# A change to a kernel

A Trainium2 kernel in raw Bass. Each change is traced through the code before it is run; then its result is given, and at the end why.

## The inputs

The reference program's inputs, by name, type and shape:

~~~text
x: float32 [32, 128, 128]
itok_B_0_8: int32 [32]
fside_Bx8_0: float32 [32, 8]
condB_sharedgateprob: float32 [32]
L0_cond_W1: float32 [10, 128, 32]
L0_cond_b1: float32 [10, 32]
L0_cond_W2: float32 [10, 32, 128]
L0_cond_b2: float32 [10, 128]
L0_cond_gamma: float32 [10, 128]
L0_cond_beta: float32 [10, 128]
L0_attn_W_in: float32 [4, 512, 128]
L0_attn_conv_w: float32 [4, 256, 4]
L0_attn_conv_b: float32 [4, 256]
L0_attn_W_x: float32 [4, 40, 256]
L0_attn_W_dt: float32 [4, 256, 8]
L0_attn_b_dt: float32 [4, 256]
L0_attn_A_log: float32 [4, 256, 16]
L0_attn_Dp: float32 [4, 256]
L0_attn_W_out: float32 [4, 128, 256]
L0_attn_ln_w: float32 [4, 128]
L0_attn_ln_b: float32 [4, 128]
L0_cond2_Wg: float32 [8, 128, 512]
L0_cond2_Wu: float32 [8, 128, 512]
L0_cond2_Wd: float32 [8, 512, 128]
L0_cond2_Sg: float32 [128, 512]
L0_cond2_Su: float32 [128, 512]
L0_cond2_Sd: float32 [512, 128]
L0_ffn_wg: float32 [128, 8]
L0_ffn_w_gate: float32 [8, 128, 512]
L0_ffn_w_down: float32 [8, 512, 128]
~~~

## The kernel

This version passes the check below. Parts that the changes do not touch are left out, as marked.

~~~python
import concourse.bass as bass
from concourse import mybir
from contextlib import ExitStack
NSEQ, T, D = 32, 128, 128
NL, DI, NS, NTAP = 4, 256, 16, 4
DTR = 8
NX = 2 * NS + DTR
G = 4
NG = NSEQ // G
TOK = G * T
NH = DI // 128
NIT = NL * NG
ADP, NLANG = 32, 10
NE, F, NF = 8, 512, 4
NE1 = NE + 1
# ... lines 16 to 19 left out
CR = 8
NDA, NHB, NGB, NDB = 4, 4, 4, 2
NK = NS // 2
NSTEP = NH * NK
ROUND = NG // 2
NPR = NS // 4
NST = NE1 * NF
# ... lines 27 to 32 stand in the diff
NXW = 3
# ... lines 34 to 52 stand in the diff
f32, bf16, i32, u32 = mybir.dt.float32, mybir.dt.bfloat16, mybir.dt.int32, mybir.dt.uint32
ALU, ACT, AX = mybir.AluOpType, mybir.ActivationFunctionType, mybir.AxisListType
ds = bass.ds
def setup_phase(nc, A, K, M):
    ctx = ExitStack()
    with ctx:
        def sb(name, shape, dt=f32):
            return ctx.enter_context(nc.sbuf_tensor(name, shape, dt))
        def sem(name):
            return ctx.enter_context(nc.semaphore(name))
# ... lines 63 to 74 left out
        rstd = sb("ad_rstd", [128, G])
# ... lines 76 to 80 left out
        psT = ctx.enter_context(nc.psum_tensor("ad_psT", [128, 512], f32))
# ... lines 82 to 84 left out
        cst, tapped, kept, xTd, xTc, hTd, hTc, summed = (sem(n) for n in ("cst", "tapped", "kept", "xTd", "xTc", "hTd", "hTc", "summed"))
# ... lines 86 to 158 left out
                        pool.tensor_scalar(diags[:, l, c, :], K["ident"][:, :], M["par"][:, l, 6 + c:7 + c], None, ALU.mult)
# ... lines 160 to 226 left out
                        ins = dve.scalar_tensor_tensor(out=K["h_res"][:, ds(g * G + q, 1), :].rearrange("p o d -> p (o d)"), in0=nrm[:, q, :], scalar=rstd[:, q:q + 1], in1=gb[p][:, q, 1, :], op0=ALU.mult, op1=ALU.add)
# ... lines 228 to 235 left out
def psw_uses():
    order = [("T", 0)] + [(what, 0) for what in PRE] + [("T", 1), ("x0", 1)]
    for i in range(NIT):
        for k in sorted(PE_AT):
            for what in PE_AT[k]:
                t = i + AHEAD[what]
                if 0 <= t < NIT:
                    order.append((what, t))
# ... lines 244 to 252 stand in the diff
    return s if i < RING0 else (s % NPR if (i - RING0) % 2 == 0 else NPR - 1 - s % NPR)
def spreads():
    held, last, count, plan = {}, {}, {}, []
    for i in range(NIT):
        for k in range(NSTEP):
# ... lines 258 to 266 left out
def wave_phase(nc, A, K, M, out):
    ctx = ExitStack()
    with ctx:
        def sb(name, shape, dt=f32):
            return ctx.enter_context(nc.sbuf_tensor(name, shape, dt))
        def ps(name, shape):
            return ctx.enter_context(nc.psum_tensor(name, shape, f32))
        def sem(name):
            return ctx.enter_context(nc.semaphore("m_" + name))
        wo, par, negA, xnT = (M[n] for n in ("wo", "par", "negA", "xnT"))
        h_res, ident, wbc = K["h_res"], K["ident"], K["wbc"]
# ... lines 278 to 283 left out
        stats = sb("stats", [128, G, 6])
# ... lines 285 to 291 stand in the diff
        soft = sb("soft", [128, NH, TOK])
        dtu = sb("dtu", [128, NH, TOK])
        xd = sb("xd", [64, TOK])
        yg = [sb(f"yg{p}", [128, NH, TOK]) for p in range(2)]
# ... lines 296 to 302 stand in the diff
        Bhi, Chi = (late[:, 2 * NPR * b:2 * NPR * (b + 1), :].rearrange("p (n s) t -> p n s t", s=2) for b in range(2))
        sg = late[:, 0:NSLG, :]
        xw = late[:, NSLG:NSLG + NXW, :]
        xin = late[:, NSLG + NXW, :].rearrange("p (q d) -> p q d", q=G)
        fwg, fwu = fw[:, 0:NXW, :], fw[:, NXW:2 * NXW, :]
        fwd = fw[:, 2 * NXW:3 * NXW, :].rearrange("p e (t d) -> p e t d", t=NF)
# ... lines 309 to 311 left out
        psG, psU = dB[1][:, 0, :], dB[1][:, 1, :]
        psT = [ps(f"psT{c}", [128, TOK]) for c in range(NH)]
        psD = psT[1]
# ... lines 315 to 318 left out
        (wcur_ld, wready, wfree, dbu, da, scan, prod, half, red, stat, moments, rs1, rs2, rstd_ok, centred, skipped, par_ok, kept_ok, exp_ok, ln_ok, dt_ok, dtu_ok, placed, silu_ok,
         ycopied, ygated, gave, moved, cleared, zero, zeroed, x_ld, x1_ok, x_st, gated, gfree, sg_ok, scaled, upped, acted, downed, sum_ok) = (sem(n) for n in names)
        b_ld, c_ld = ([sem(f"{n}_ld{j}") for j in range(NS // 2)] for n in "bc")
        g_ld, ud_ld = ([sem(f"{n}_ld{j}") for j in range(NXW)] for n in ("fg", "fud"))
# ... lines 323 to 338 left out
        def at_least(eng, sm, v):
            if v > 0:
                eng.wait_ge(sm, v)
# ... lines 342 to 351 left out
        with nc.Block() as block:
            @block.sync
            def _(sp):
# ... lines 355 to 379 left out
                def load_x(d):
                    if d == 0:
                        sp.wait_ge(prod, NSTEP * RING0)
                    at_least(sp, x1_ok, d)
                    sp.dma_start(xin, A["x"][G * d:G * (d + 1)].rearrange("b t d -> t b d")).then_inc(x_ld, 16)
# ... lines 385 to 387 left out
                def load_gate(a):
                    e = a % NE1
                    if a < NXW:
                        sp.wait_ge(moved, helped(NSTEP * NIT))
                        sp.wait_ge(zeroed, 16 * 2 * NE)
                    else:
                        sp.wait_ge(gated, use_g(NF * (a - NXW) + NF - 1) + 1)
                    sp.dma_start(fwg[:, a % NXW, :], A["Wg"][e] if e < NE else A["Sg"]).then_inc(g_ld[a % NXW], 16)
                def load_updown(a):
                    e = a % NE1
                    at_least(sp, downed, NF * (a - NXW + 1))
                    sp.dma_start(fwu[:, a % NXW, :], A["Wu"][e] if e < NE else A["Su"]).then_inc(ud_ld[a % NXW], 16)
                    sp.dma_start(fwd[:, a % NXW, :, :], (A["Wd"][e] if e < NE else A["Sd"]).rearrange("(t p) d -> p t d", p=128)).then_inc(ud_ld[a % NXW], 16)
# ... lines 401 to 406 left out
                for i in range(NIT):
                    for k in range(NSTEP):
                        if i + 1 < NIT and k == 9:
# ... lines 410 to 412 left out
                        if k == 10 and i + 2 < NIT:
                            weights(i + 2)
# ... lines 415 to 429 stand in the diff
                    pe.wait_ge(centred, t + 1)
                    at_least(pe, wfree, W["T", t])
                    for q in range(G):
                        ins = pe.transpose(psW[:, q * T:(q + 1) * T], xc[:, q, :], ident[:, :])
# ... lines 434 to 462 left out
                def project(t):
                    pe.wait_ge(ygated, NH * (t + 1))
                    pe.wait_ge(wfree, W["outT", t])
                    for c in range(NH):
                        ins = pe.matmul(psW[:, :], lhsT=wo[:, layer(t) * NH + c, :], rhs=yg[t % 2][:, c, :], start=(c == 0), stop=(c == NH - 1))
                    ins.then_inc(wready, 1)
                def turn_back(t):
                    pe.wait_ge(wfree, W["out", t])
                    pe.matmul(psW[:, :], lhsT=ident[:, :], rhs=flat(group(t)), start=True, stop=False)
                    for q in range(G):
                        ins = pe.matmul(psW[:, q * T:(q + 1) * T], lhsT=yg[t % 2][:, 0, q * T:(q + 1) * T], rhs=ident[:, :], start=False, stop=(q == G - 1))
                    ins.then_inc(wready, 1)
                def transpose_x(d):
                    pe.wait_ge(x1_ok, d + 1)
                    if d == 0:
                        pe.wait_ge(scan, NSTEP * (FIRST - 1))
                    at_least(pe, gfree, use_t(d))
                    for q in range(G):
                        ins = pe.transpose(psG[:, q * T:(q + 1) * T], h_res[:, G * d + q, :], ident[:, :])
                    ins.then_inc(gated, 1)
                def gate(n):
                    e, f = expert(n)
                    if f == 0:
                        pe.wait_ge(g_ld[e % NXW], 16 * (n // (NF * NXW) + 1))
                    pe.wait_ge(gfree, use_g(n))
                    pe.matmul(psG, lhsT=fwg[:, e % NXW, f * 128:(f + 1) * 128], rhs=flat(n // NST), start=True, stop=True).then_inc(gated, 1)
                def up(n):
                    e, f = expert(n)
                    if f == 0:
                        pe.wait_ge(ud_ld[e % NXW], 32 * (n // (NF * NXW) + 1))
                        pe.wait_ge(scaled, n // NF + 1)
                    at_least(pe, acted, n)
                    pe.matmul(psU, lhsT=fwu[:, e % NXW, f * 128:(f + 1) * 128], rhs=xw[:, e % NXW, :], start=True, stop=True).then_inc(upped, 1)
                def down(n):
                    e, f = expert(n)
# ... lines 498 to 504 stand in the diff
                        if not 0 <= t < NIT:
# ... lines 506 to 508 left out
                        if what == "outT":
                            project(t)
# ... lines 511 to 518 left out
                pre(1, "x0")
                for i in range(NIT):
# ... lines 521 to 541 stand in the diff
                    act.wait_ge(rstd_ok, t + 1)
                    if t > 0:
                        act.wait_ge(wready, W["T", t - 1] + 1)
                    for q in range(G):
                        ins = act.activation(xc[:, q, :], h_res[:, group(t) * G + q, :], ACT.Identity, scale=rstd[:, q:q + 1], bias=nmr[:, q:q + 1])
                    ins.then_inc(centred, 1)
                def pre(t, what):
                    c, p, lay = int(what[-1] == "1"), t % 2, layer(t)
                    if what == "params":
# ... lines 551 to 554 left out
                        act.activation(Acur[p][:, :], negA[:, lay, :], ACT.Copy).then_inc(par_ok, 1)
                        act.wait_ge(par_ok, t + 1)
                    if what == "norm":
                        act.wait_ge(wready, W["T", t] + 1)
                        act.activation(xnT[:, :, NTAP - 1:NTAP - 1 + T], psW[:, :].rearrange("p (q t) -> p q t", q=G), ACT.Identity,
                                       scale=parc[:, 0:1], bias=parc[:, 1:2]).then_inc(wfree, 1)
# ... lines 561 to 628 left out
                def place_gate(n):
                    act.wait_ge(gated, use_g(n) + 1)
                    if n == 0:
                        act.wait_ge(prod, NSTEP * RING0)
                    at_least(act, downed, n + 1 - NSLG)
                    act.activation(sg[:, n % NSLG, :], psG, ACT.Copy).then_inc(gfree, 1)
                def silu_gates(v):
                    act.wait_ge(gfree, use_g(NB * v + NB - 1) + 1)
                    lo = NB * v % NSLG
                    for a, b in ((lo, min(lo + NB, NSLG)), (0, lo + NB - NSLG)):
                        if b > a:
                            ins = act.activation(sg[:, a:b, :], sg[:, a:b, :], ACT.Silu)
                    ins.then_inc(sg_ok, 1)
                def place_sum(d):
                    act.wait_ge(downed, NST * (d + 1))
                    act.activation(flat(d), psD[:, :], ACT.Copy).then_inc(sum_ok, 1)
# ... lines 645 to 649 left out
                for i in range(NIT):
                    for k in range(NSTEP):
                        if k > 0 and assisted(i, k - 1):
# ... lines 653 to 665 stand in the diff
                                place_delta(i - 1)
                            if what == "added" and i > 0:
                                added(i - 1)
                            if what == "sums1" and i > 0:
# ... lines 670 to 672 left out
                            if what == "dtu1" and i < RING0:
# ... lines 674 to 676 left out
                            if what == "turn0" and i >= RING0:
                                place_dtu(i, 0)
# ... lines 679 to 688 stand in the diff
                    ins = dve.memset(dA[b][:, :, :, 0:1], 0.0)
                ins.then_inc(cleared, 1)
                dve.wait_ge(cleared, 1)
                def input_term(i, k):
                    n, c, s = NSTEP * i + k, k // NK, pair(i, k)
# ... lines 694 to 700 left out
                    dve.tensor_tensor(dB[b][:, :, :], (psT[c] if i < RING0 else psT[0])[:, :].unsqueeze(1).broadcast_to([128, 2, TOK]), tile(Blo, Bhi, slot(i, s)), ALU.mult).then_inc(dbu, 1)
# ... lines 702 to 725 left out
                def act_product(n):
                    dve.wait_ge(sg_ok, n // NB + 1)
                    dve.wait_ge(upped, n + 1)
                    dve.tensor_tensor(sg[:, n % NSLG, :], sg[:, n % NSLG, :], psU, ALU.mult).then_inc(acted, 1)
                for t in range(2):
                    statistics(t)
                for i in range(NIT):
                    for k in range(NSTEP):
                        if k == 6 and i + 2 < NIT:
                            statistics(i + 2)
                        input_term(i, k)
# ... lines 737 to 742 stand in the diff
                pool.wait_ge(zero, 1)
                pool.memset(zrow.rearrange("p (n d) -> p n d", d=RW)[:, :, D:D + 1], FAR).then_inc(zero, 1)
                def deviation(t):
# ... lines 746 to 750 left out
                    pool.tensor_tensor(rstd[:, :], vare[:, :], K["nhalf"][:, :], ALU.pow).then_inc(rs2, 1)
                    pool.wait_ge(rs2, t + 1)
                    pool.tensor_tensor(nmr[:, :], negm[:, :], rstd[:, :], ALU.mult).then_inc(rstd_ok, 1)
# ... lines 754 to 770 left out
                def weigh_states(i, k):
# ... lines 772 to 776 left out
                    if i >= FIRST and k in PAIRED:
                        ins.then_inc(half, 1)
                        pool.wait_ge(half, len(PAIRED) * (i - FIRST) + PAIRED.index(k) + 1)
                        ins = pool.tensor_tensor(gg[k % NGB][:, 0, :], gg[k % NGB][:, 0, :], gg[k % NGB][:, 1, :], ALU.add)
                    ins.then_inc(prod, 1)
                def add_x(d):
                    pool.wait_ge(x_ld, 16 * (d + 1))
                    pool.wait_ge(wfree, W["out", NL * ROUND - ROUND + d] + 1)
                    pool.tensor_tensor(residents(d), residents(d), xin, ALU.add).then_inc(x1_ok, 1)
                def scale(a):
                    d, e = a // NE1, a % NE1
                    pool.wait_ge(gfree, use_t(d) + 1)
                    at_least(pool, upped, NF * (a - NXW + 1))
                    pool.tensor_tensor(xw[:, e % NXW, :].rearrange("p (q t) -> p q t", q=G), residents(d), wbc[:, e, G * d:G * (d + 1)].unsqueeze(2).broadcast_to([128, G, T]), ALU.mult).then_inc(scaled, 1)
# ... lines 791 to 794 left out
                for i in range(NIT):
                    for k in range(NSTEP):
                        weigh_states(i, k)
# ... lines 798 to 804 stand in the diff
                        for what in POOL_AT.get(k, ()):
                            if what == "gate1" and i > 0:
                                gate(i - 1, 1)
                            if what == "gate0":
                                gate(i, 0)
                            if what == "rstd" and i + 2 < NIT:
                                deviation(i + 2)
                            if what == "dt" and i + 1 < NIT:
                                time_step(i + 1)
# ... lines 814 to 819 stand in the diff
        def sb(name, shape, dt=f32):
            return ctx.enter_context(nc.sbuf_tensor(name, shape, dt))
        def sem(name):
# ... lines 823 to 829 stand in the diff
        xin = [sb(f"xin{p}", [128, G, D]) for p in range(2)]
        x1g = [sb(f"x1g{p}", [128, G, D]) for p in range(2)]
        x1T = [sb(f"x1T{p}", [128, G, T]) for p in range(2)]
        xw = [sb(f"xw{b}", [128, G, T]) for b in range(NXW)]
        sg = [sb(f"sg{b}", [128, TOK]) for b in range(NSG)]
        ac = [sb(f"ac{b}", [128, TOK]) for b in range(NAC)]
# ... lines 836 to 845 left out
        bank = [ctx.enter_context(nc.psum_tensor(f"d_bank{b}", [128, 512], f32)) for b in range(8)]
        psG, psU, psD, psT, psM = bank[0:2], bank[2:4], bank[4], bank[5], bank[6:8]
        psL, psR, psN = psM[0][:, 0:G * NE], psM[0][:, 64:64 + 2 * G * NE], psT[:, 0:NE]
        names = "x_ld0 x_ld1 x1 trans xT scaled gated upped silued acted summed sum_ok logits tokens log_ok tok_ok".split()
        Q = {n: sem(n) for n in names}
        w_ld = [sem(f"w_ld{e}") for e in range(NE1)]
        wgu_ld = [sem(f"wgu_ld{e}") for e in range(NE1)]
        x1_ok, trans, xT_ok, scaled, gated, upped, silued, acted, summed, sum_ok, logits, tokens, log_ok, tok_ok = (
            Q[n] for n in ("x1 trans xT scaled gated upped silued acted summed sum_ok logits tokens log_ok tok_ok").split())
        x_ld = [Q["x_ld0"], Q["x_ld1"]]
        x_st, scat = K["x_st"], K["scat"]
        chain, made, built, diff_ok, exp_ok, masked, ranked, slots_ok, counted = (
            sem(n) for n in "chain made built diff_ok exp_ok masked ranked slots_ok counted".split())
        NCHAIN = 25
# ... lines 860 to 884 stand in the diff
                for p in range(2):
                    sp.dma_start(K["ewg"][p][:, :], A["w_gate"][p]).then_inc(K["ew_ld"][p], 16)
# ... lines 887 to 893 stand in the diff
                    n += 1
                    ins.then_inc(made, 1)
# ... lines 896 to 905 stand in the diff
                    pool.wait_ge(tok_ok, CR + g + 1)
                    pool.wait_ge(slots_ok, CR + g + 1)
                    for q in range(G):
# ... lines 909 to 915 stand in the diff
                for e in range(NE):
                    pool.memset(rank[:, e:e + 1], float(NE - e))
# ... lines 918 to 921 left out
                for p in range(2):
                    pool.memset(tok[p][:, :, D:RW], 0.0)
# ... lines 924 to 926 left out
                pool.tensor_copy(tid[:, :], tid_i[:, :])
# ... lines 928 to 934 stand in the diff
                        if e == 6:
                            scatter(2 * h)
# ... lines 937 to 948 stand in the diff
                def down(h, r):
# ... lines 950 to 959 stand in the diff
                        pe.wait_ge(sum_ok, CR + g - NDF + 1)
                    at_least(pe, log_ok, CR + g)
                    at_least(pe, slots_ok, CR + g)
                    for q in range(G):
                        ins = pe.matmul(psL[:, q * NE:(q + 1) * NE], lhsT=h_res[:, G * g + q, :], rhs=K["wr"][:, :], start=True, stop=True)
                    ins.then_inc(logits, 1)
# ... lines 966 to 968 left out
                    ins.then_inc(tokens, 1)
                def ranks(g):
                    pe.wait_ge(built, 1)
                    pe.wait_ge(masked, CR + g + 1)
                    pe.matmul(psR, lhsT=tri[:, :], rhs=m12[:, :, :, :].rearrange("p q c e -> p (q c e)"), start=True, stop=False)
# ... lines 974 to 993 stand in the diff
                        for g in posts(h, r, 0):
                            post(g)
                        for g in posts(h, r, 9):
# ... lines 997 to 1003 stand in the diff
                ranks(NG - 1)
# ... lines 1005 to 1014 stand in the diff
                    p = g % 2
                    act.wait_ge(tokens, CR + g + 1)
                    at_least(act, scat[p], 64 * (g - p))
                    act.activation(tok[p][:, :, 0:D], psM[1][:, :].rearrange("p (q d) -> p q d", q=G), ACT.Copy).then_inc(tok_ok, 1)
# ... lines 1019 to 1027 stand in the diff
                        for g in posts(h, r, 8):
                            ratio(g)
                        act.wait_ge(gated, CR + n + 1)
                        at_least(act, acted, CR + n + 1 - NSG)
                        act.activation(sg[r % NSG][:, :], psG[r % 2][:, :], ACT.Silu).then_inc(silued, 1)
                        if h + 1 < NDT and r == 14:
                            copy_x(h + 1)
                    act.wait_ge(summed, CR + NST * (h + 1))
                    act.activation(sums(NDF + h).rearrange("p q d -> p (q d)"), psD[:, :], ACT.Copy).then_inc(sum_ok, 1)
                tokens_out(NG - 1)
# ... lines 1038 to 1045 stand in the diff
                def over_e(v):
                    return v[:, :].unsqueeze(2).broadcast_to([128, G, NE])
                def over_q(v):
# ... lines 1049 to 1057 stand in the diff
                    dve.tensor_copy(lg[:, :, :].rearrange("p q e -> p (q e)"), psL).then_inc(log_ok, 1)
                def choose(g, n, c, vals, best):
                    link(dve.tensor_reduce(best[:, :], vals[:, :, :], AX.X, ALU.max), g, n + 1)
                    link(dve.tensor_tensor(eq[:, :, :], vals[:, :, :], over_e(best), ALU.is_equal), g, n + 2)
                    link(dve.tensor_tensor(score[:, :, :], eq[:, :, :], rank[:, :].unsqueeze(1).broadcast_to([128, G, NE]), ALU.mult), g, n + 3)
                    link(dve.tensor_reduce(keep[:, :], score[:, :, :], AX.X, ALU.max), g, n + 4)
                    link(dve.tensor_tensor(m12[:, :, c, :], score[:, :, :], over_e(keep), ALU.is_equal), g, n + 5)
                def first_choice(g):
                    dve.wait_ge(built, 1)
                    dve.wait_ge(log_ok, CR + g + 1)
# ... lines 1068 to 1070 left out
                def second_choice(g):
                    choose(g, 6, 1, l2, mx2)
                    dve.tensor_tensor(diff[:, :], mx2[:, :], mx1[:, :], ALU.subtract).then_inc(diff_ok, 1)
                def count(g):
# ... lines 1075 to 1077 left out
                    dve.tensor_tensor(cnt[:, G, :, :], cnt[:, G - 1, :, :], m12[:, G - 1, :, :], ALU.add).then_inc(masked, 1)
                def weigh(g):
                    p = g % 2
                    dve.wait_ge(exp_ok, CR + g + 1)
# ... lines 1082 to 1087 left out
                def slots(g):
                    p = g % 2
                    pr = psR.rearrange("p (q c e) -> p q c e", q=G, c=2)
                    dve.wait_ge(ranked, CR + g + 1)
                    dve.tensor_scalar(far[:, :, :, :], pr, float(CAP), FAR, ALU.is_ge, ALU.mult)
                    link(dve.tensor_tensor(place[:, :, :, :], pr, over_q(sgn), ALU.mult), g, 21)
                    link(dve.tensor_tensor(place[:, :, :, :], place[:, :, :, :], over_q(base), ALU.add), g, 22)
                    link(dve.tensor_tensor(place[:, :, :, :], place[:, :, :, :], far[:, :, :, :], ALU.add), g, 23)
# ... lines 1096 to 1106 stand in the diff
                        for g in posts(h, r, 3):
                            first_choice(g)
# ... lines 1109 to 1116 left out
                        dve.wait_ge(silued, CR + n + 1)
                        dve.wait_ge(upped, CR + n + 1)
                        at_least(dve, summed, CR + n + 1 - NAC)
                        dve.tensor_tensor(ac[r % NAC][:, :], sg[r % NSG][:, :], psU[r % 2][:, :], ALU.mult).then_inc(acted, 1)
# ... lines 1121 to 1128 left out
                dve.tensor_tensor(K["first"][:, :, :], row[:, :].unsqueeze(1).broadcast_to([128, NE, NCH]), psN.unsqueeze(2).broadcast_to([128, NE, NCH]), ALU.is_lt)
def sparse_phase(nc, A, K, out):
    ctx = ExitStack()
    with ctx:
        def sb(name, shape, dt=f32):
            return ctx.enter_context(nc.sbuf_tensor(name, shape, dt))
        def sem(name):
            return ctx.enter_context(nc.semaphore("e_" + name))
        NHT = CAP // 512
        HC = NCH // NHT
# ... lines 1139 to 1144 left out
        bank = [ctx.enter_context(nc.psum_tensor(f"e_bank{b}", [128, 512], f32)) for b in range(8)]
        psT, psH, psE = bank[0:2], bank[2:6], bank[6:8]
        x_ld = [sem("x_ld0"), sem("x_ld1")]
        picked, homed, weighted, trans, copied, upped, gelud, downed, evac, added = (
            sem(n) for n in "picked homed weighted trans copied upped gelud downed evac added".split())
        tokens = out.rearrange("b t d -> (b t) d")
        def at_least(eng, sm, v):
            if not (isinstance(v, int) and v <= CR):
                eng.wait_ge(sm, v)
# ... lines 1154 to 1157 left out
        with nc.Block() as block:
            @block.sync
            def _(sp):
                for p in range(2):
                    sp.wait_ge(K["scat"][p], 16 * 2 * NSEQ // 2)
                for e in range(NE):
# ... lines 1164 to 1168 left out
                    for c in range(2):
                        sp.dma_start(dx[c][p][:, :, :], A["disp"][c, e].rearrange("(n p) d -> p n d", p=128)).then_inc(x_ld[p], 16)
# ... lines 1171 to 1177 stand in the diff
                    if e > 0:
# ... lines 1179 to 1184 left out
                pool.wait_ge(added, 16 * NCH * NE)
            @block.tensor
            def _(pe):
                for sm in (trans, upped, downed):
                    pe.sem_inc(sm, CR)
                def up(e, p, j, c):
                    h = NHT * e + c
                    if c == 0:
                        pe.wait_ge(w_ld[p], 32 * (j + 1))
                    pe.wait_ge(picked, CR + h + 1)
                    at_least(pe, copied, CR + h - 1)
                    for q in range(4):
                        ins = pe.transpose(psT[c][:, q * 128:(q + 1) * 128], dx[1][p][:, 4 * c + q, 0:D], K["ident"][:, :])
                    ins.then_inc(trans, 1)
                    pe.wait_ge(copied, CR + h + 1)
                    for f in range(NF):
                        at_least(pe, gelud, CR + NF * (h - 1) + f + 1)
                        pe.matmul(psH[f][:, :], lhsT=wg[p][:, f * 128:(f + 1) * 128], rhs=dT[c][:, :], start=True, stop=True).then_inc(upped, 1)
                def down(e, p, c):
                    h = NHT * e + c
                    pe.wait_ge(gelud, CR + NF * (h + 1))
                    at_least(pe, evac, CR + h - 1)
                    for q in range(4):
                        for f in range(NF):
                            ins = pe.matmul(psE[c][:, q * 128:(q + 1) * 128], lhsT=ht[c][:, f, q * 128:(q + 1) * 128], rhs=wd[p][:, f, :], start=(f == 0), stop=(f == NF - 1))
                    ins.then_inc(downed, 1)
# ... lines 1211 to 1228 left out
            def _(dve):
# ... lines 1230 to 1232 left out
                def pick(e, c):
                    p, at = e % 2, slice(HC * c, HC * (c + 1))
# ... lines 1235 to 1245 left out
                for e in range(NE):
# ... lines 1247 to 1258 left out
                    for c in range(NHT):
                        h = NHT * e + c
                        at = slice(HC * c, HC * (c + 1))
                        dve.wait_ge(downed, CR + h + 1)
                        dve.tensor_tensor(eos[p][:, at, :], psE[c][:, :].rearrange("p (q d) -> p q d", q=HC),
                                          dx[1][p][:, at, D + 2].unsqueeze(2).broadcast_to([128, HC, D]), ALU.mult).then_inc(evac, 1)
def mega(nc, A, out):
    ctx = ExitStack()
    with ctx:
        def sb(c, name, shape, dt=f32):
            return c.enter_context(nc.sbuf_tensor(name, shape, dt))
        K = {
            "h_res": sb(ctx, "h_res", [128, NSEQ, D]),
            "ident": sb(ctx, "ident", [128, 128]),
            "eps": sb(ctx, "eps", [128, G]),
            "nhalf": sb(ctx, "nhalf", [128, G]),
            "x_st": [ctx.enter_context(nc.semaphore(f"x_st{p}")) for p in range(2)],
            "scat": [ctx.enter_context(nc.semaphore(f"scat{p}")) for p in range(2)],
            "ew_ld": [ctx.enter_context(nc.semaphore(f"ew_ld{p}")) for p in range(2)],
# ... lines 1278 to 1283 stand in the diff
                "wo": sb(c2, "wo", [128, NL * NH, D]),
# ... lines 1285 to 1294 left out
            K["first"] = sb(c5, "first", [128, NE, NCH], i32)
# ... lines 1296 to 1333 left out
~~~

## The check

Each version is built for the chip and then run in the instruction-level simulator with its race detector on. The run must end, and the outputs must be finite and agree with the reference within bounds. A version can fail by a data race, a semaphore race, a deadlock, NaN or inf, wrong values, a read of memory that it has not written, or a refusal by the build. The simulator fills memory that was never written with NaN and refuses most reads of bytes that still belong to an earlier tile.

## Change 1, to the kernel above

~~~diff
--- before.py
+++ after.py
@@ -27,6 +27,7 @@
 NB = NE1
 NDF = NG // 2
 NDT = NG - NDF
+NSTR = NDF * NST + NB
 FIRST = NL * ROUND - 1
 RING0 = FIRST - 2
 NSLG = NB + 3
@@ -34,19 +35,19 @@
 PRE = ("x0", "x1", "z0", "z1", "bcdt", "dt0", "dt1")
 AHEAD = {"x0": 2, "x1": 1, "z0": 1, "z1": 1, "bcdt": 1, "dt0": 1, "dt1": 1, "outT": -1, "out": -1, "T": 2}
 PE_AT = {0: ["x1"], 1: ["z0"], 2: ["z1"], 4: ["bcdt"], 6: ["dt0"], 7: ["dt1"], 8: ["outT"], 9: ["out"], 12: ["T"], 14: ["x0"]}
-SUM_FIRST = (1, 2, 3, 4, 5, 6, 7, 9, 10, 11, 12, 13, 14, 15)
-ACT_AT = {1: ["params", "dtu1", "norm"], 2: ["turn0"], 4: ["sums1", "x0"], 5: ["x1"], 6: ["z0"], 7: ["z1", "silu"], 10: ["bcdt", "turn1"], 11: ["dt0"],
+SUM_FIRST = (7, 15)
+ACT_AT = {1: ["params", "dtu1", "norm"], 2: ["turn0"], 4: ["sums1", "x0"], 5: ["x1"], 6: ["z0"], 7: ["z1", "silu"], 8: ["bcdt"], 10: ["turn1"], 11: ["dt0"],
           12: ["sums0", "dt1", "softplus"], 13: ["outT"], 14: ["added"], 15: ["centre", "dtu0"]}
 GIVEN = {4: 0, 9: 5, 13: 8}
-POOL_AT = {3: ["gate1"], 6: ["rstd"], 10: ["dt"], 11: ["dtu"], 12: ["gate0"]}
-G_AT = [-8, -7, -6, -5, -4, -3, -2, 0, 1]
-C_AT = [-3, -2, -1, 0, 1, 2, 3, 5, 6]
-U_AT = [5, 7, 9, 10, 12, 13, 15, 17, 19]
-V_AT = [7, 9, 10, 12, 13, 15, 17, 19, 21]
-D_AT = [9, 9, 10, 12, 13, 15, 17, 19, 21]
-T_AT = 4
+POOL_AT = {1: ["gate1"], 6: ["rstd"], 10: ["dt"], 11: ["dtu"], 12: ["gate0"]}
+G_AT = [-11, -9, -7, -6, -5, -4, -2, 0, 1]
+C_AT = [-5, -3, -2, -1, 0, 1, 3, 5, 7]
+U_AT = [5, 7, 9, 11, 13, 15, 17, 19, 20]
+V_AT = [7, 9, 11, 13, 15, 17, 19, 20, 21]
+D_AT = [9, 10, 12, 14, 16, 18, 20, 21, 22]
+T_AT, X_AT = 3, 9
 P_SUM = 11
-PAIRED = [0, 1, 2, 5, 7, 8, 9, 13, 14, 15]
+PAIRED = [0, 2, 3, 5, 7, 8, 9, 13, 14, 15]
 LNEXP = "natural_log_exp_and_others"
 FAR = 65536.0
 RW = D + 4
@@ -244,9 +245,9 @@
     order += [("outT", NIT - 1), ("out", NIT - 1)]
     return {use: n for n, use in enumerate(order)}
 def stream(at, i, k):
-    return [NB * v + m for v in range(NDF * NF) for m in range(NB) if NSTEP * (FIRST + v) + at[m] == NSTEP * i + k]
+    return [NB * v + m for v in range(NDF * NF + 1) for m in range(NB) if NSTEP * (FIRST + v) + at[m] == NSTEP * i + k]
 def openings(at, i, k, lead):
-    return [n // NF for n in range(NDF * NST) if n % NF == 0 and NSTEP * (FIRST + n // NB) + at[n % NB] - lead == NSTEP * i + k]
+    return [n // NF for n in range(NSTR) if n % NF == 0 and NSTEP * (FIRST + n // NB) + at[n % NB] - lead == NSTEP * i + k]
 def pair(i, k):
     return k if k < NK else (k - NK if i < RING0 else NSTEP - 1 - k)
 def slot(i, s):
@@ -285,7 +286,7 @@
         mv = sb("mv", [128, G, 2])
         vare, rstd, negm, nmr = (sb(n, [128, G]) for n in ("vare", "rstd", "negm", "nmr"))
         spare = sb("spare", [128, 1])
-        xc = sb("xc", [128, G, D])
+        xc = K["part"][:, :].rearrange("p (q d) -> p q d", q=G)
         u = [sb(f"u{p}", [128, NH, TOK]) for p in range(2)]
         sz = [sb(f"sz{p}", [128, NH, TOK]) for p in range(2)]
         dt = [sb(f"dt{p}", [128, NH, G, T]) for p in range(2)]
@@ -296,7 +297,7 @@
         Blo = sb("Blo", [128, NPR, 2, TOK])
         Clo = sb("Clo", [128, NPR, 2, TOK])
         late = sb("late", [128, 4 * NPR, TOK])
-        fw = sb("fw", [128, 3 * NXW, F])
+        fw = K["fw"]
         dA = [sb(f"dA{b}", [128, 2, G, T]) for b in range(NDA)]
         hh = [sb(f"hh{b}", [128, 2, TOK]) for b in range(NHB)]
         gg = [sb(f"gg{b}", [128, 2, TOK]) for b in range(NGB)]
@@ -415,15 +416,20 @@
                         if k in (1, 5) and 1 <= i <= NE:
                             clear(2 * (i - 1) + k // 5)
                         d = (i - (FIRST - 1)) // NF
-                        if i % NF == (FIRST - 2) % NF and 0 <= d + 1 < NDF and k == 0:
+                        if i % NF == (FIRST - 2) % NF and 0 <= d + 1 <= NDF and k == 0:
                             load_x(d + 1)
-                        if i % NF == (FIRST - 1) % NF and 0 <= d < NDF and k == 4:
+                        if i % NF == (FIRST - 1) % NF and 0 <= d <= NDF and k == 4:
                             store_x(d)
                         for a in openings(G_AT, i, k, 10):
                             load_gate(a)
                         for a in openings(U_AT, i, k, 10):
                             load_updown(a)
-                sp.wait_ge(zeroed, 16 * 2 * NE)
+                a = NSTR // NF + 1
+                load_gate(a)
+                load_updown(a)
+                for b in (a - 1, a):
+                    sp.wait_ge(g_ld[b % NXW], 16 * (b // NXW + 1))
+                    sp.wait_ge(ud_ld[b % NXW], 32 * (b // NXW + 1))
             @block.tensor
             def _(pe):
                 def transposes(t):
@@ -498,7 +504,7 @@
                     pe.wait_ge(acted, n + 1)
                     if n % NST == 0:
                         at_least(pe, sum_ok, n // NST)
-                    pe.matmul(psD[:, :], lhsT=fwd[:, e % NXW, f, :], rhs=sg[:, n % NSLG, :], start=(n % NST == 0), stop=(n % NST == NST - 1)).then_inc(downed, 1)
+                    pe.matmul(psD[:, :], lhsT=fwd[:, e % NXW, f, :], rhs=sg[:, n % NSLG, :], start=(n % NST == 0), stop=(n % NST == NST - 1 or n == NSTR - 1)).then_inc(downed, 1)
                 def work(i, k):
                     for what in PE_AT.get(k, ()):
                         t = i + AHEAD[what]
@@ -521,21 +527,28 @@
                     for k in range(NSTEP):
                         if k in SUM_FIRST:
                             sum_states(i, k)
-                        for n in stream(D_AT, i, k):
-                            down(n)
                         for n in stream(U_AT, i, k):
                             up(n)
-                        if k == T_AT and i >= FIRST - 1 and (i - FIRST + 1) % NF == 0 and (i - FIRST + 1) // NF < NDF:
+                        if k == T_AT and i >= FIRST - 1 and (i - FIRST + 1) % NF == 0:
                             transpose_x((i - FIRST + 1) // NF)
                         for n in stream(G_AT, i, k):
                             gate(n)
                         work(i, k)
+                        for n in stream(D_AT, i, k):
+                            down(n)
                         if k % NK == 0:
                             skip(i, k // NK)
                         if k not in SUM_FIRST:
                             sum_states(i, k)
-                project(NIT - 1)
-                turn_back(NIT - 1)
+                for k in range(NSTEP):
+                    for n in stream(U_AT, NIT, k):
+                        up(n)
+                    for n in stream(D_AT, NIT, k):
+                        down(n)
+                    if k == 2:
+                        project(NIT - 1)
+                    if k == 4:
+                        turn_back(NIT - 1)
             @block.scalar
             def _(act):
                 def centre(t):
@@ -653,13 +666,16 @@
                             move_given(i, k - 1)
                         for n in stream(C_AT, i, k):
                             place_gate(n)
-                        if k == T_AT + 5 and i >= FIRST - 1 and (i - FIRST + 1) % NF == 0 and (i - FIRST + 1) // NF < NDF:
+                        if k == X_AT and i >= FIRST - 1 and (i - FIRST + 1) % NF == 0:
                             place_x((i - FIRST + 1) // NF)
                         if k == P_SUM and i > FIRST and (i - FIRST) % NF == 0:
                             place_sum((i - FIRST) // NF - 1)
                         for what in ACT_AT.get(k, ()):
                             if i + 1 < NIT:
                                 pre(i + 1, what)
+                            if what == "silu" and i + 1 == NIT:
+                                silu_gates(i - FIRST)
+                                act.preload_act_table_set(LNEXP)
                             if what == "centre" and i + 2 < NIT:
                                 centre(i + 2)
                             if what == "outT" and i > 0:
@@ -679,10 +695,11 @@
                             if what == "turn1" and i >= RING0:
                                 place_dtu(i, 1)
                         decay(i, k)
-                place_sum(NDF - 1)
                 copy_sums(NIT - 1, 1)
                 place_delta(NIT - 1)
                 added(NIT - 1)
+                act.wait_ge(downed, NSTR)
+                act.activation(K["part"][:, :], psD[:, :], ACT.Copy).then_inc(sum_ok, 1)
             @block.vector
             def _(dve):
                 for b in range(NDA):
@@ -737,6 +754,9 @@
                         scan_step(i, k)
                         for n in stream(V_AT, i, k):
                             act_product(n)
+                for k in range(NSTEP):
+                    for n in stream(V_AT, NIT, k):
+                        act_product(n)
             @block.gpsimd
             def _(pool):
                 pool.memset(zrow, 0.0).then_inc(zero, 1)
@@ -798,7 +818,7 @@
                         for a in GIVEN:
                             if GIVEN[a] == k and assisted(i, a):
                                 give(i, a)
-                        if k == 1 and i >= FIRST - 1 and (i - FIRST + 1) % NF == 0 and (i - FIRST + 1) // NF < NDF:
+                        if k == 1 and i >= FIRST - 1 and (i - FIRST + 1) % NF == 0:
                             add_x((i - FIRST + 1) // NF)
                         for a in openings(U_AT, i, k, 2):
                             scale(a)
@@ -814,6 +834,9 @@
                             if what == "dtu" and i + 1 < NIT:
                                 time_input(i + 1)
                 gate(NIT - 1, 1)
+                for k in range(NSTEP):
+                    for a in openings(U_AT, NIT, k, 2):
+                        scale(a)
 def dense_phase(nc, A, K, out):
     ctx = ExitStack()
     with ctx:
@@ -823,7 +846,7 @@
             return ctx.enter_context(nc.semaphore("d_" + name))
         NSG, NAC = 3, 3
         DLAG = 2
-        P_AT = (DLAG + 1, DLAG + 17)
+        P_AT = [(10, 23)] + [(DLAG + 1, DLAG + 17)] * (NDT - 1)
         wbc, h_res, ident = K["wbc"], K["h_res"], K["ident"]
         wgu = sb("wgu", [128, NE1, 2, F])
         wdn = sb("wdn", [128, NE1, NF, D])
@@ -860,25 +883,40 @@
         def at_least(eng, sm, v):
             if not (isinstance(v, int) and v <= CR):
                 eng.wait_ge(sm, v)
+        fw = K["fw"]
+        fwd = fw[:, 2 * NXW:3 * NXW, :].rearrange("p e (t d) -> p e t d", t=NF)
+        kept = {(0, e): (NDF * NE1 + e) % NXW for e in (NB // NF, NB // NF + 1)}
+        def first(h):
+            return NB if h == 0 else 0
+        def gate_w(h, e, f):
+            at = slice(f * 128, (f + 1) * 128)
+            return fw[:, kept[h, e], at] if (h, e) in kept else wgu[:, e, 0, at]
+        def up_w(h, e, f):
+            at = slice(f * 128, (f + 1) * 128)
+            return fw[:, NXW + kept[h, e], at] if (h, e) in kept else wgu[:, e, 1, at]
+        def down_w(h, e, f):
+            return fwd[:, kept[h, e], f, :] if (h, e) in kept else wdn[:, e, f, :]
+        def x_of(h):
+            return h_res[:, G * NDF:G * (NDF + 1), :] if h == 0 else x1T[h % 2][:, :, :]
         def posts(h, r, at):
-            return [2 * h + j for j in range(2) if 2 * h + j < NG - 1 and r == P_AT[j] + at]
+            return [2 * h + j for j in range(2) if 2 * h + j < NG - 1 and r == P_AT[h][j] + at]
         def sums(g):
             return h_res[:, G * g:G * (g + 1), :]
         with nc.Block() as block:
             @block.sync
             def _(sp):
                 def load_x(h):
-                    at_least(sp, x1_ok, CR + h - 1)
+                    at_least(sp, x1_ok, CR + h - 2)
                     sp.dma_start(xin[h % 2][:, :, :], A["x"][(NDF + h) * G:(NDF + h + 1) * G].rearrange("b t d -> t b d")).then_inc(x_ld[h % 2], 16)
-                load_x(0)
-                for e in range(NE1):
+                for e in [a % NE1 for a in range(NB // NF + 2, NB // NF + 2 + NE1)]:
                     sp.dma_start(wgu[:, e, 0, :], A["Wg"][e] if e < NE else A["Sg"]).then_inc(wgu_ld[e], 16)
                     sp.dma_start(wgu[:, e, 1, :], A["Wu"][e] if e < NE else A["Su"]).then_inc(wgu_ld[e], 16)
                     sp.dma_start(wdn[:, e, :, :], (A["Wd"][e] if e < NE else A["Sd"]).rearrange("(t p) d -> p t d", p=128)).then_inc(w_ld[e], 16)
-                    if e == 1:
+                    if e == NB // NF + 3:
                         load_x(1)
-                for h in range(NDT):
-                    sp.wait_ge(x1_ok, CR + h + 1)
+                load_x(2)
+                for h in range(1, NDT):
+                    sp.wait_ge(x1_ok, CR + h)
                     sp.dma_start(out[(NDF + h) * G:(NDF + h + 1) * G].rearrange("b t d -> t b d"), x1g[h % 2][:, :, :]).then_inc(x_st[h % 2], 16)
                     if h + 2 < NDT:
                         load_x(h + 2)
@@ -887,7 +925,7 @@
                     sp.dma_start(K["ewd"][p][:, :, :], A["w_down"][p].rearrange("(t p) d -> p t d", p=128)).then_inc(K["ew_ld"][p], 16)
             @block.gpsimd
             def _(pool):
-                pool.sem_inc(scaled, CR)
+                pool.sem_inc(scaled, CR + NB // NF)
                 n = 0
                 def link(ins):
                     nonlocal n
@@ -896,10 +934,10 @@
                     pool.wait_ge(made, n)
                 def scale(h, e):
                     m = NE1 * h + e
-                    if e == 0:
-                        pool.wait_ge(xT_ok, CR + h + 1)
-                    at_least(pool, upped, CR + NF * (m - NXW) + NF)
-                    pool.tensor_tensor(xw[m % NXW][:, :, :], x1T[h % 2][:, :, :],
+                    if e == 0 and h > 0:
+                        pool.wait_ge(xT_ok, CR + h)
+                    at_least(pool, upped, CR + max(NF * (m - NXW) + NF, NB if m - NXW >= NB // NF else 0))
+                    pool.tensor_tensor(xw[m % NXW][:, :, :], x_of(h),
                                        wbc[:, e, G * (NDF + h):G * (NDF + h + 1)].unsqueeze(2).broadcast_to([128, G, T]), ALU.mult).then_inc(scaled, 1)
                 def scatter(g):
                     p = g % 2
@@ -909,7 +947,7 @@
                         for c in range(2):
                             pool.indirect_dma_start(A["disp"].rearrange("c e s d -> (c e s) d"), bass.IndirectOffsetOnAxis(ap=idx[p][:, q, c:c + 1], axis=0),
                                                     tok[p][:, q, :], None, bounds_check=2 * NSLOT - 1, oob_is_err=False).then_inc(scat[p], 16)
-                for e in range(NXW):
+                for e in range(NB // NF, NB // NF + NXW):
                     scale(0, e)
                 link(pool.memset(ones[:, :], 1.0))
                 link(pool.affine_select(out=tri[:, :], in_=ones[:, :], compare_op=ALU.is_gt, fill=0.0, base=0, pattern=[[1, 128]], channel_multiplier=-1))
@@ -928,7 +966,7 @@
                 pool.tensor_copy(row[:, :], row_i[:, :]).then_inc(built, 1)
                 for h in range(NDT):
                     for e in range(NE1):
-                        if h > 0 or e >= NXW:
+                        if h > 0 or e >= NB // NF + NXW:
                             scale(h, e)
                         if e == 1 and h > 0:
                             scatter(2 * h - 1)
@@ -937,12 +975,14 @@
                 scatter(NG - 1)
             @block.tensor
             def _(pe):
-                for sm in (trans, gated, upped, summed, logits, tokens, ranked):
+                for sm in (trans, logits, tokens, ranked):
                     pe.sem_inc(sm, CR)
+                for sm in (gated, upped, summed):
+                    pe.sem_inc(sm, CR + NB)
                 def transpose_x(h):
                     p = h % 2
-                    pe.wait_ge(x1_ok, CR + h + 1)
-                    at_least(pe, xT_ok, CR + h)
+                    pe.wait_ge(x1_ok, CR + h)
+                    at_least(pe, xT_ok, CR + h - 1)
                     for q in range(G):
                         ins = pe.transpose(psT[:, q * T:(q + 1) * T], x1g[p][:, q, :], ident[:, :])
                     ins.then_inc(trans, 1)
@@ -950,10 +990,12 @@
                     n = NST * h + r
                     if r == 0:
                         at_least(pe, sum_ok, CR + h)
-                    if h == 0 and r % NF == 0:
+                    if h == 0 and r == first(0):
+                        pe.matmul(psD[:, :], lhsT=ident[:, :], rhs=K["part"][:, :], start=True, stop=False)
+                    if h < 2 and r % NF == 0 and (h, r // NF) not in kept:
                         pe.wait_ge(w_ld[r // NF], 16)
                     pe.wait_ge(acted, CR + n + 1)
-                    ins = pe.matmul(psD[:, :], lhsT=wdn[:, r // NF, r % NF, :], rhs=ac[r % NAC][:, :], start=(r == 0), stop=(r == NST - 1))
+                    ins = pe.matmul(psD[:, :], lhsT=down_w(h, r // NF, r % NF), rhs=ac[r % NAC][:, :], start=(r == 0), stop=(r == NST - 1))
                     ins.then_inc(summed, 1)
                 def post(g):
                     if g >= NDF:
@@ -974,20 +1016,20 @@
                     pe.matmul(psR, lhsT=ones[:, :], rhs=cnt[:, 0:G, :, :].rearrange("p q c e -> p (q c e)"), start=False, stop=True).then_inc(ranked, 1)
                 def body(h):
                     p = h % 2
-                    for r in range(NST):
+                    for r in range(first(h), NST):
                         n = NST * h + r
                         e, f = r // NF, r % NF
-                        if r == 0:
-                            pe.wait_ge(xT_ok, CR + h + 1)
-                        if h == 0 and f == 0:
+                        if h > 0 and r == 0:
+                            pe.wait_ge(xT_ok, CR + h)
+                        if h < 2 and f == 0 and (h, e) not in kept:
                             pe.wait_ge(wgu_ld[e], 32)
                         at_least(pe, silued, CR + n - 1)
-                        pe.matmul(psG[r % 2][:, :], lhsT=wgu[:, e, 0, f * 128:(f + 1) * 128], rhs=x1T[p][:, :, :], start=True, stop=True).then_inc(gated, 1)
-                        if f == 0:
+                        pe.matmul(psG[r % 2][:, :], lhsT=gate_w(h, e, f), rhs=x_of(h), start=True, stop=True).then_inc(gated, 1)
+                        if f == 0 or r == first(h):
                             pe.wait_ge(scaled, CR + NE1 * h + e + 1)
                         at_least(pe, acted, CR + n - 1)
-                        pe.matmul(psU[r % 2][:, :], lhsT=wgu[:, e, 1, f * 128:(f + 1) * 128], rhs=xw[(NE1 * h + e) % NXW][:, :, :], start=True, stop=True).then_inc(upped, 1)
-                        if r >= DLAG:
+                        pe.matmul(psU[r % 2][:, :], lhsT=up_w(h, e, f), rhs=xw[(NE1 * h + e) % NXW][:, :, :], start=True, stop=True).then_inc(upped, 1)
+                        if r >= first(h) + DLAG:
                             down(h, r - DLAG)
                         if h + 1 < NDT and r == 12:
                             transpose_x(h + 1)
@@ -997,7 +1039,6 @@
                             ranks(g)
                     for r in range(NST - DLAG, NST):
                         down(h, r)
-                transpose_x(0)
                 for h in range(NDT):
                     body(h)
                 post(NG - 1)
@@ -1005,10 +1046,11 @@
                 pe.matmul(psN, lhsT=ones[:, :], rhs=cnt[:, G, 0, :], start=True, stop=True).then_inc(counted, 1)
             @block.scalar
             def _(act):
-                for sm in (xT_ok, silued, sum_ok, tok_ok, exp_ok):
+                for sm in (xT_ok, sum_ok, tok_ok, exp_ok):
                     act.sem_inc(sm, CR)
+                act.sem_inc(silued, CR + NB)
                 def copy_x(h):
-                    act.wait_ge(trans, CR + h + 1)
+                    act.wait_ge(trans, CR + h)
                     at_least(act, upped, CR + NST * (h - 1))
                     act.activation(x1T[h % 2][:, :, :].rearrange("p q t -> p (q t)"), psT[:, :], ACT.Copy).then_inc(xT_ok, 1)
                 def tokens_out(g):
@@ -1019,9 +1061,8 @@
                 def ratio(g):
                     act.wait_ge(diff_ok, CR + g + 1)
                     act.activation(e2[:, :], diff[:, :], ACT.Exp).then_inc(exp_ok, 1)
-                copy_x(0)
                 for h in range(NDT):
-                    for r in range(NST):
+                    for r in range(first(h), NST):
                         n = NST * h + r
                         for g in posts(h, r, 3):
                             tokens_out(g)
@@ -1038,8 +1079,9 @@
                 ratio(NG - 1)
             @block.vector
             def _(dve):
-                for sm in (x1_ok, acted, log_ok, chain, diff_ok, masked, slots_ok):
+                for sm in (x1_ok, log_ok, chain, diff_ok, masked, slots_ok):
                     dve.sem_inc(sm, CR)
+                dve.sem_inc(acted, CR + NB)
                 def link(ins, g, n):
                     ins.then_inc(chain, 1)
                     dve.wait_ge(chain, CR + NCHAIN * g + n)
@@ -1049,9 +1091,10 @@
                     return v[:, :, :].unsqueeze(1).broadcast_to([128, G, 2, NE])
                 def residual(h):
                     p = h % 2
-                    at_least(dve, trans, CR + h - 1)
-                    at_least(dve, x_st[p], 8 * (h - p))
-                    dve.wait_ge(x_ld[p], 8 * (h - p + 2))
+                    at_least(dve, trans, CR + h - 2)
+                    if h > 2:
+                        dve.wait_ge(x_st[p], 16 * ((h - 1) // 2))
+                    dve.wait_ge(x_ld[p], 16 * ((h + 1) // 2))
                     dve.tensor_tensor(x1g[p][:, :, :], xin[p][:, :, :], h_res[:, G * (NDF + h):G * (NDF + h + 1), :], ALU.add).then_inc(x1_ok, 1)
                 def logits_out(g):
                     dve.wait_ge(logits, CR + g + 1)
@@ -1096,11 +1139,10 @@
                     link(dve.tensor_tensor(place[:, :, :, :], place[:, :, :, :], m12[:, :, :, :], ALU.mult), g, 24)
                     link(dve.tensor_reduce(dest[:, :, :], place[:, :, :, :], AX.X, ALU.add), g, 25)
                     dve.tensor_copy(idx[p][:, :, :], dest[:, :, :]).then_inc(slots_ok, 1)
-                residual(0)
                 for h in range(NDT):
-                    for r in range(NST):
+                    for r in range(first(h), NST):
                         n = NST * h + r
-                        if h + 1 < NDT and r == 4:
+                        if h + 1 < NDT and r == first(h) + 1:
                             residual(h + 1)
                         for g in posts(h, r, 2):
                             logits_out(g)
@@ -1171,7 +1213,7 @@
             @block.gpsimd
             def _(pool):
                 for p in range(2):
-                    pool.wait_ge(K["x_st"][p], 16 * NDT // 2)
+                    pool.wait_ge(K["x_st"][p], 16 * (p + 1))
                 for e in range(NE):
                     p = e % 2
                     pool.wait_ge(homed, e + 1)
@@ -1278,6 +1320,8 @@
             "wbc": sb(ctx, "wbc", [128, NE1, NSEQ]),
             "sgp": sb(ctx, "sgp", [128, NSEQ]),
             "wr": sb(ctx, "wr", [128, NE]),
+            "part": sb(ctx, "part", [128, TOK]),
+            "fw": sb(ctx, "fw", [128, 3 * NXW, F]),
         }
         with ExitStack() as c2:
             M = {
~~~

### Trace

**1. Hunks in order.**
- Constants: adds NSTR, re-times the `*_AT` tables, and changes SUM_FIRST and PAIRED.
- `stream` and `openings`: run to 17 slices instead of 16.
- `xc` and `fw` become `K["part"]` and `K["fw"]`.
- SP: a fifth load_x/store_x, weight set 39, and closing waits; the old `zeroed` wait goes.
- PE in the wave: `down` moves after `work`, gets a new stop flag, and a tail loop is added.
- ACT, DVE and Pool in the wave: fifth group, extra silu, tails, and a copy of psD to `part`.
- Dense: starts at r=9 of h=0 with operands in fw and h_res, shifted counts for x1_ok, trans, xT_ok and x_st, a new load order, and P_AT per h.
- Sparse: new x_st counts.
- mega: two new SBUF tensors.

**2. Constants.** NIT=32, FIRST=15, RING0=13, NB=9, NDF=NDT=4, NST=36, NSLG=12, NXW=3, so NSTR=153=17·9. Slice v=16 sits at i=31 and its late entries spill to i=32. U gives 17, 19, 20, so k=1, 3, 4. V gives 17, 19, 20, 21. D gives 16 to 22, so k=0 to 6. PE, DVE and Pool each have a tail for their part. G and C end at 1 and 7, inside i=31. Nothing is dropped.

**3. Do the new tables keep n in order?** Last entry against the next slice's first: G 1 < 5, C 7 < 11, U 20 < 21, V 21 < 23, D 22 < 25. All hold.

**4. Can the PE waits cycle?** Take PE at i=30.
- gate(142), k=0, needs ACT's place_gate(141) at k=3. `x1` needs ACT k=4.
- gate(143), k=1, needs ACT k=5. `z1`, k=2, needs ACT k=6.
- transpose_x(4), k=3, needs place_gate(143) at ACT k=7, which precedes `z1` and `silu` there.
- ACT's bcdt at k=8 needs PE k=4, behind `z1`'s release at ACT k=7.
- place_x at ACT k=9 needs PE k=3; gate(144) at PE k=5 needs that place_x.

ACT runs about four steps ahead of PE, and the depths NDA, NHB and NGB of 4 each leave room. No cycle appears.

**5. Does moving `down` after `work` close a loop through sg?** place_gate(n) waits `downed, n+1-NSLG`. Member m4 at ACT (i+1,0) needs the previous slice's down m1 at PE k=10. m5 at (i+1,1) needs down m2 at PE k=12, after the transpose, which needs `centred` from ACT k=15. m6 at (i+1,3) needs down m3 at PE k=14, behind `x0`, freed by `norm` at ACT (i+1,1). m7 at k=5 needs down m4 at PE (i+1,0), behind `x1`, freed by x0 at ACT k=4. m8 at k=7 needs down m5 at PE k=2, behind `z1`, freed at ACT k=6. Each prerequisite precedes its user.

**6. Pool's gate1 moves to k=1.** It would wait for ACT's sums1 at k=4. ACT reaches k=4 with decays 0 to 3, the last reusing the slot of scan (i-1,15). PE sums step 15 first, because 15 is in SUM_FIRST. Pool has already issued products 0 and 1. This clears. At k=7, sums0 at ACT k=12 likewise finds its sum issued before gate m1.

**7. Fifth group.** load_x(4) fires at i=29 k=0, add_x(4) at i=30 k=1, transpose at k=3, store_x at k=4, place_x at k=9. add_x waits `W["out", NL*ROUND - ROUND + d] + 1`, which for d=4 is use t=16, group 4's first layer; its last layer is t=28. Can Pool add x too early, or race with the write into h_res?
- added(28) runs on ACT at i=29 k=14.
- Pool first issues weigh_states(30,0), the product that consumes step (30,0)'s scan. That scan needs decay(30,0), which ACT issues after added(28).
- The Trainium skill's PSUM page says ScalarE's queue is strict FIFO, and the code's own ScalarE loops in the wave signal only on their last instruction.

So the addition is ordered through da and scan, though the named wait is too weak. The bodies of decay, scan_step and weigh_states are partly left out, so this rests on the data flow their names show.

**8. store_x(4) against place_x(4).** Both bodies are left out. The ordering against place_x's overwrite of the group is not printed, and nothing in the diff makes d=4 special there.

**9. Weights past the end.** n=152 opens a=38 (slot 2); a=39 goes to slot 0. load_gate(39) waits for gate 147 and load_updown(39) for 148 downs, both past the last use of a=36. Slot 2 holds 13 loads (2, 5, …, 38) and slot 0 holds 14 (0, …, 39), matching `b // NXW + 1`. Dense `kept` gives 38%3=2 and 39%3=0. The removed `zeroed` wait survives in load_gate for a<NXW.

**10. Sums.** place_sum fires at i=19, 23, 27, 31, d=0 to 3, so the removed tail call is covered. down(144) starts a fresh psD sum after sum_ok 4; down(152) stops it. ACT waits downed 153 and copies to `part`. The last reader of xc, transposes(31), finished before ACT's norm(31), which waits its wready. No WAR remains.

**11. Wave tail.** Pool runs gate(31,1) after ACT's copy_sums, then scale(38), which needs upped 144. PE's project at k=2 needs gate(31,1); up(152) at k=4 needs scaled 39. ACT's place_delta follows project. silu_gates(16) is called at i=31 after place_gate(152) at k=7. No cycle.

**12. Dense counters, h=0.** gated, upped, summed, silued and acted begin at CR+9 and scaled at CR+2. Unit r=9 waits silued CR+8 (met), scaled CR+3 (first scale, e=2), and gated CR+10 on ACT. xw slot 2 is reused at m=5 after upped CR+12, units up to r=11. summed ends at CR+36, as place of sums expects.

**13. Partial sum.** The identity matmul with start=True precedes down(0,9), whose start is false, so it accumulates. The PSUM page states that the first_mm write overwrites and later ones add. All operands are fp32 SBUF.

**14. x path.** x1_ok and trans count from h=1. Residual 1 waits x_ld[1] 16, residual 2 x_ld[0] 16, residual 3 x_ld[1] 32 and x_st[1] 16. Loads 1 and 2 are issued up front, load 3 after x1_ok CR+1. transpose(h) waits CR+h. x1T's first writer is copy_x(1); h=0 reads h_res group 4, already transposed by place_x. ACT overwrites that group only after summed CR+36, so after every up, gate and scale of h=0.

**15. Weights in dense.** Order 4..8, 0..3. h=0 waits e=4..8; h=1 waits all, including 2 and 3, since `kept` names only h=0. No stale read.

**16. Posts and sparse.** P_AT[0]=(10,23) with offset 9 ends at r=32, below 36. scatter(0) sits after scale(0,6); ranks(0) at r=19 precedes e=7. Dense stores give x_st 16 and 32, equal to `16 * (p + 1)`.

**17. Space.** fw is 18432 B and part 2048 B. In the wave they replace the same bytes; dense's printed buffers are far from the 208 KiB limit. The setup total cannot be formed.

**18. Weighing.** No certain fault emerged. The riskiest access is add_x(4) on group 4, closed by ACT's order of added(28) before decay(30,0) and Pool's product (30,0). What remains is the hidden store/place_x order. A pass is forecast, with a data race the main alternative.

Verdict before the run: it passes the check (chance of passing: 74 in 100).

### Result

The version passed the check. It also gave the right result on a Trainium2 chip.

## Why change 1 passed

A near version deadlocked:

~~~text
DeadlockException: Deadlock detected!
simulate(): machine quiescent with 41 timeline(s) still parked — deadlock:
  core 0 I-18104: parked on SemWait { wait: SyncWait { sync_type: semaphore, id: 196, ant_name: Some("d_x1"), wait_mode: sem_ge_imm, wait_value: Some(9), wait_reg: None }, receive_overhead_ns: 0 }
  core 0 I-18164: parked on SemWait { wait: SyncWait { sync_type: semaphore, id: 201, ant_name: Some("d_upped"), wait_mode: sem_ge_imm, wait_value: Some(24), wait_reg: None }, receive_overhead_ns: 35 }
[cut]
~~~

From that version to this one:

~~~diff
--- before.py
+++ after.py
@@ -1143,5 +1143,5 @@
                     for r in range(first(h), NST):
                         n = NST * h + r
-                        if h + 1 < NDT and r == 4:
+                        if h + 1 < NDT and r == first(h) + 1:
                             residual(h + 1)
                         for g in posts(h, r, 2):
~~~

The dense phase now starts group h=0 at `first(0)` = 9, so its loops run r = 9 to 35. The place that could most easily break is an action tied to a fixed r. Beyond the starting `sem_inc` of CR, `residual(h + 1)` is the only printed producer of `x1_ok` on DVE, and the line `if h + 1 < NDT and r == first(h) + 1:` fires it at r=10 for h=0 and r=1 later.

With `r == 4`, h=0 never reaches it, so residual(1) is never issued. Residual 2 and 3 would come at r=4 of h=1 and h=2.

The message fits. `d_x1` is parked at 9 = CR+1: `transpose_x(1)` on PE waits `x1_ok, CR + h`, and the SP store for h=1 waits the same value. The message does not say which of the two I-18104 is.

`d_upped` is parked at 24, which is Pool's `scale(0, 6)`: m=6, CR + 4·(6−3) + 4 = 24. PE issues `transpose_x(h + 1)` at r=12 after unit 12's up, which brings upped to CR+9+4 = 21. PE stops there, so 24 never comes, likely the same stall.

The deciding rule is in the code: a wait needs an increment that is issued. In the passing version residual(1) needs only x_ld[1], which SP loads early.

The trace in hindsight. The forecast was right. Step 14 took the residual counts as given: it listed what residual 1 to 3 wait for and that transpose(h) waits CR+h, but never tested whether `residual(1)` is issued in a loop that starts at r=9. That trigger, the line the near version got wrong, is nowhere in the trace. P_AT[0] and scatter(0) were checked in step 16, but the fixed triggers `r == 12` (transpose_x) and `r == 14` (copy_x) were not; both lie past 9, so they still fire for h=0. Step 17 says only that dense's printed buffers are "far from the 208 KiB limit", which holds, but many buffers are left out, so the whole total was not shown. Steps 7 and 8 rested on left-out bodies; the pass shows the checker found no race there, and the chip run gave the right result. No step's stated number proved false on recount.

To carry over. When a change starts a loop later for one group, check every action keyed to a fixed loop index, and confirm that each semaphore's first increment is still issued.
